# Recommendation-model tower: embedding lookups, pairwise dot products and a three-layer network

A Trainium2 kernel in raw Bass, and a series of changes to it. Each change is traced through the code, then its result is given.

The kernel handles 2048 samples in eight chunks of 256. Sixteen embedding fields are fetched by indirect DMAs on `gpsimd` and transposed on `tensor`; ten fields come from one-hot matmuls against tables split into high and low parts. `scalar` assembles `et`, `tensor` forms per-sample dot products in `g_ps`, and these return as `zt_raw` through DRAM, or for the last chunk through transposes into PSUM (steps A and V). Three layers follow in `m_ps`, and `scalar` sends each row of outputs out. Every engine except `gpsimd`, which issues its gathers in a loop of its own, walks the same list `PLAN`, and counting semaphores order the engines against each other.

## The inputs

The reference program's inputs, by name, type and shape:

~~~text
r_dense_features: float32 [2048, 128]
ids: int32 [2048, 26]
tbl_0: float32 [12500, 128]
tbl_1: float32 [1000, 128]
tbl_2: float32 [1250, 128]
tbl_3: float32 [1000, 128]
tbl_4: float32 [1000, 128]
tbl_5: float32 [1000, 128]
tbl_6: float32 [1000, 128]
tbl_7: float32 [12500, 128]
tbl_8: float32 [12500, 128]
tbl_9: float32 [125000, 128]
tbl_10: float32 [1000, 128]
tbl_11: float32 [1250, 128]
tbl_12: float32 [1000, 128]
tbl_13: float32 [12500, 128]
tbl_14: float32 [1000, 128]
tbl_15: float32 [1250, 128]
tbl_16: float32 [1000, 128]
tbl_17: float32 [1000, 128]
tbl_18: float32 [12500, 128]
tbl_19: float32 [12500, 128]
tbl_20: float32 [1000, 128]
tbl_21: float32 [12500, 128]
tbl_22: float32 [12500, 128]
tbl_23: float32 [1000, 128]
tbl_24: float32 [1250, 128]
tbl_25: float32 [1000, 128]
W_top1: float32 [607, 512]
b_top1: float32 [512]
W_top2: float32 [512, 256]
b_top2: float32 [256]
W_top3: float32 [256, 1]
~~~

## The kernel

This version passes the check below.

~~~python
from contextlib import ExitStack
from itertools import accumulate
import concourse.bass as bass
from concourse import mybir
B, F, D = 2048, 26, 128
H1, H2 = 512, 256
NPAIR = F * (F - 1) // 2
ONE_HOT = (1, 3, 4, 5, 6, 10, 12, 14, 16, 17)
ROWS = 1000
GATHERED = tuple(f for f in range(F) if f not in ONE_HOT)
NO, NG = len(ONE_HOT), len(GATHERED)
COLUMNS = GATHERED + ONE_HOT
CH = 256
NCH = B // CH
TILES = CH // 128
GROUPS = CH // 4
FW = F + 1
KT = 8
KP = ROWS // KT
SPLIT = KP // 16 * 16
TILE_W = 128 * FW
ET_TILES = 3
PHASE = (
    "O5 Z0 Z1 G4 X0 G5 T0 O6 G6 Z2 K0 O7 G7 W0 T1 K1 O8 D0 D1 D2 T2 D3 D4 D5 O9 T3 D6 D7 D8 K2 G0 O0 G1 "
    "M0 G2 T4 Y0 G3 O1 T5 O2 O3 T6 O4 T7").split()
LAST = (
    "O5 Z0 Z1 G4 X0 G5 T0 O6 G6 Z2 K0 O7 G7 W0 T1 K1 O8 D0 D1 D2 T2 D3 D4 D5 O9 T3 D6 D7 D8 K2 G0 T4 G1 "
    "M0 G2 T5 Y0 G3 z0 z1 x0 k0 z2 k1 k2 T6 T7 m0").split()
TAIL = (
    "G4 Y0 G5 G6 x0 G7 A0 A1 A2 A3 V0 A4 A5 z0 V1 A6 z1 k0 V2 z2 k1 k2 m0 y0").split()
AHEAD = 5
G_STEPS = 8
def later(kind, n):
    if kind == "O" and n < AHEAD:
        return 1
    if kind in "ZXKMY":
        return -2
    return -1 if kind in "WDAVZXKMYzxkmy" or kind == "G" and n >= G_STEPS // 2 else 0
PLAN = [(step[0].upper(), p + later(step[0], int(step[1:])), int(step[1:])) for p in range(-1, NCH + 1)
        for step in (PHASE if p < NCH - 1 else LAST if p < NCH else TAIL)
        if 0 <= p + later(step[0], int(step[1:])) < NCH]
SIZES = (4, 4, 4, 4)
FIELD_AT = list(accumulate(SIZES, initial=0))
TR_TABLES = max(SIZES)
TR_HALF = len(SIZES)
TR_SLOTS = TILES * TR_HALF
PAIRS = (NO + 1) // 2
G_BANKS = 4
G_GROUPS = GROUPS // G_BANKS
ID_RING = 2
OH_RING = 12
ROW_RING = 6
STAGES = 5
def ends_pair(n):
    return n % 2 == 1 or n == NO - 1
STARTED = [x for x in PLAN if x[0] == "T" or x[0] == "O" and x[2] % 2 == 0]
SLOT = {x: i for i, x in enumerate(STARTED)}
EMPTIED = {(kind, c, n - n % 2 if kind == "O" else n): i for i, (kind, c, n) in enumerate(
    x for x in PLAN if x[0] == "T" or x[0] == "O" and ends_pair(x[2]))}
BLOCKS = ((6, 4, 0, 0), (14, 4, 0, 80), (10, 4, 1, 0), (0, 2, 1, 64), (22, 2, 1, 116), (24, 2, 1, 124),
          (2, 2, 2, 0), (4, 2, 2, 48), (18, 4, 2, 92))
KZ = 3
ZW = KZ * 128
W_READY = 1 + 2 * (KZ + 2)
BIAS_ROW = ZW - 1
BLOCKS_END = ZW - 4
QUARTERS = 4
ET_BANKS = 4
LANDED = [16 * sum(block[2] == part for block in BLOCKS) for part in range(KZ)]
LAST_GROUPS = (((6, 7, 8, 9), (0,), "A"), ((14, 15, 16, 17), (1,), "V"), ((10, 11, 12, 13), (2,), "A"),
               ((0, 1, 22, 23), (3, 4), "V"), ((24, 25, 2, 3), (5, 6), "V"), ((4, 5), (7,), "A"),
               ((18, 19, 20, 21), (8,), "V"))
LAST_OF_PART = (1, 4, 6)
def z_inputs():
    rows = [-1] * ZW
    for i0, n, part, at in BLOCKS:
        for j in range(i0 + 1, FW):
            for i in range(i0, i0 + n):
                r = part * 128 + at + (j - i0 - 1) * n + i - i0
                if j == F:
                    rows[r] = D + COLUMNS[i]
                elif j > i:
                    a, b = sorted((COLUMNS[i], COLUMNS[j]))
                    rows[r] = D + F + a * (F - 1) - a * (a - 1) // 2 + b - a - 1
    return rows
def rows_use(c, n):
    i = c * TR_SLOTS + n
    landed = sum(16 * SIZES[j % TR_HALF] for j in range(i % ROW_RING, i + 1, ROW_RING))
    return i % ROW_RING, landed
def wait(eng, sem, value):
    if value > 0:
        eng.wait_ge(sem, value)
def dlrm_tower(nc, dense_t, ids_gather, ids_one_hot, tables, w1_dense, w1_z, w2, b2, w3, out):
    f32, f32r, i32 = mybir.dt.float32, mybir.dt.float32r, mybir.dt.int32
    ALU, ACT = mybir.AluOpType, mybir.ActivationFunctionType
    ctx = ExitStack()
    with ctx:
        def sb(name, shape, dt=f32):
            return ctx.enter_context(nc.sbuf_tensor(name, shape, dt))
        def banks(name, n):
            return [ctx.enter_context(nc.psum_tensor(f"{name}{i}", [128, 512], f32)) for i in range(n)]
        def sem(name):
            return ctx.enter_context(nc.semaphore(name))
        ident = sb("ident", [128, 128])
        first_row = sb("first_row", [128, 1])
        table_hi = sb("table_hi", [128, NO, KT, D], f32r)
        table_lo = sb("table_lo", [128, NO, KT, D], f32r)
        idx = sb("idx", [128, NCH * TILES * NG], i32)
        rows = sb("rows", [128, ROW_RING, TR_TABLES, D])
        idb = sb("idb", [128, ID_RING, 2, CH], i32)
        one_hot = sb("one_hot", [128, OH_RING, CH], f32r)
        xt = [sb(f"xt{i}", [128, CH]) for i in range(2)]
        et = sb("et", [128, ET_TILES * TILE_W])
        gram = sb("gram", [128, GROUPS * F])
        zt_raw = sb("zt_raw", [128, KZ, CH])
        x_parts = [sb(f"x_{part}", [128, CH], f32r) for part in ("hi", "lo")]
        zt_parts = [sb(f"zt_{part}", [128, KZ, CH], f32r) for part in ("hi", "lo")]
        h1_parts = [sb(f"h1_{part}", [128, H1 // 128, CH], f32r) for part in ("hi", "lo")]
        h2 = sb("h2", [128, H2 // 128, CH])
        y = h2[0:1, 0, :]
        spare = et[:, (ET_TILES - 1) * TILE_W:]
        raw = sb("raw", [128, 1024])
        W = KT * D
        staging = [spare[:, i * W:(i + 1) * W] for i in range(3)] + [raw[:, 0:W], gram[:, 0:W]]
        table = [staging[n % STAGES].rearrange("p (k d) -> p k d", k=KT) for n in range(NO)]
        flat_h2, flat_z = [t[:, :, :].rearrange("p a b -> p (a b)") for t in (h2, zt_raw)]
        w1_raw = [flat_h2, flat_z[:, 0:H1], raw[:, 0:H1], spare[:, W:W + H1]]
        w1_again = raw[:, H1:2 * H1]
        w2_raw = spare[:, 0:W]
        w1_parts = [sb(f"w1_{part}", [128, 1 + KZ, H1], f32r) for part in ("hi", "lo")]
        w2_parts = [sb(f"w2_{part}", [128, H1 // 128, H2], f32r) for part in ("hi", "lo")]
        w3s = sb("w3s", [128, H2 // 128])
        b2s = sb("b2s", [128, H2 // 128])
        gram_rows = nc.dram_tensor("gram_rows", (F, F, QUARTERS, GROUPS), f32).ap()
        et_ps = banks("et_ps", ET_BANKS)
        g_ps = banks("g_ps", 2)
        m_ps = banks("m_ps", 2)
        idx_in = [sem(f"idx_in{i}") for i in range(2)]
        idb_in = [sem(f"idb_in{i}") for i in range(ID_RING)]
        table_in = [sem(f"table_in{n}") for n in range(NO)]
        xt_in = [sem(f"xt_in{i}") for i in range(2)]
        w_in = [sem(f"w_in{i}") for i in range(KZ + 3)]
        consts = sem("consts")
        table_hi_done = sem("table_hi_done")
        table_lo_done = sem("table_lo_done")
        w_ready = sem("w_ready")
        one_set = sem("one_set")
        z_in = [sem(f"z_in{n}") for n in range(KZ)]
        a_done = sem("a_done")
        a_copied_act = sem("a_copied_act")
        a_copied_dve = sem("a_copied_dve")
        ones_turned = sem("ones_turned")
        v_done = sem("v_done")
        written = sem("written")
        g_cleared = sem("g_cleared")
        rows_in = [sem(f"rows_in{j}") for j in range(ROW_RING)]
        oh_ready = sem("oh_ready")
        oh_used = sem("oh_used")
        t_done = sem("t_done")
        et_copied = sem("et_copied")
        xt_copied = sem("xt_copied")
        g_done = sem("g_done")
        g_copied = sem("g_copied")
        zt_hi_done = sem("zt_hi_done")
        zt_split = sem("zt_split")
        x_hi_done = sem("x_hi_done")
        x_split = sem("x_split")
        x_used = sem("x_used")
        h1_sums = sem("h1_sums")
        h1_hi_done = sem("h1_hi_done")
        h1_split = sem("h1_split")
        h2_sums = sem("h2_sums")
        h2_done = sem("h2_done")
        y_sums = sem("y_sums")
        y_copied = sem("y_copied")
        y_out = sem("y_out")
        waits_apart = sem("waits_apart")
        block = ctx.enter_context(nc.Block())
        def apart(eng):
            eng.sem_inc(waits_apart, 1)
        def et_tile(tile):
            return et[:, tile % ET_TILES * TILE_W:(tile % ET_TILES + 1) * TILE_W]
        def et_fields(tile, f, n):
            return et_tile(tile).rearrange("d (b f) -> d f b", f=FW)[:, f:f + n, :]
        def write_gram(eng, c):
            eng.wait_ge(g_copied, (c + 1) * G_BANKS)
            for part in range(KZ):
                wait(eng, z_in[part], c * LANDED[part])
            for q in range(QUARTERS):
                src = gram[32 * q + 1:32 * q + FW, :].rearrange("j (i g) -> j i g", i=F)
                eng.dma_start(gram_rows[:, :, q, :], src).then_inc(written, 16)
        def read_block(eng, c, n):
            i0, width, part, at = BLOCKS[n]
            eng.wait_ge(written, (c + 1) * 16 * QUARTERS)
            wait(eng, zt_split, c * KZ)
            if part == KZ - 1:
                eng.wait_ge(one_set, 1)
            src = gram_rows[i0:F, i0:i0 + width].rearrange("j i q g -> j i (q g)")
            eng.dma_start(zt_raw[at:at + width * (F - i0), part, :], src).then_inc(z_in[part], 16)
        turned = et_tile(TILES * NCH - 3)[0:GROUPS, 0:QUARTERS * ZW].rearrange("g (q r) -> g q r", q=QUARTERS)
        def last_z(part):
            return (g_ps + et_ps[ET_BANKS - 1:])[part][:, 0:CH]
        def a_copies(name, n):
            return sum(who == name for _, _, who in LAST_GROUPS[:n + 1])
        def await_turned(eng, n):
            wait(eng, a_copied_act, a_copies("A", n))
            wait(eng, a_copied_dve, a_copies("V", n))
        def copy_group(copy, n, done):
            columns, blocks, _ = LAST_GROUPS[n]
            for block in blocks:
                i0, width, part, at = BLOCKS[block]
                src = et_ps[n % ET_BANKS][0:GROUPS, columns.index(i0) * 128:(columns.index(i0) + width) * 128]\
                    .rearrange("g (i q j) -> g q j i", i=width, q=QUARTERS)[:, :, i0 + 1:FW, :]
                rows_at = part * 128 + at
                last = copy(turned[:, :, rows_at:rows_at + width * (F - i0)]
                            .rearrange("g q (j i) -> g q j i", i=width), src)
            last.then_inc(done, 1)
        @block.sync
        def _(sp):
            def load_ids(pair):
                c, i = divmod(pair, PAIRS)
                before, half = divmod(pair - ID_RING, PAIRS)
                wait(sp, oh_ready, (before * NO + min(2 * half + 2, NO)) * KT)
                n = min(2, NO - 2 * i)
                src = ids_one_hot[c:c + 1, 2 * i:2 * i + n, :]
                sp.dma_start(idb[:, pair % ID_RING, 0:n, :], src.broadcast_to([128, n, CH]))\
                    .then_inc(idb_in[pair % ID_RING], 16)
            def load_dense(c):
                wait(sp, xt_copied, c - 1)
                wait(sp, x_split, c - 1)
                sp.dma_start(xt[c % 2][:, :], dense_t[:, c * CH:(c + 1) * CH]).then_inc(xt_in[c % 2], 16)
            first = TILES * NG
            sp.dma_start(idx[:, 0:first], ids_gather[:, 0:first]).then_inc(idx_in[0], 16)
            load_ids(0)
            for n, f in enumerate(ONE_HOT):
                if n >= STAGES:
                    sp.wait_ge(table_lo_done, n - STAGES + 1)
                src = tables[f].rearrange("(p k) d -> p k d", k=KT)
                sp.dma_start(table[n][0:SPLIT], src[0:SPLIT]).then_inc(table_in[n], 16)
                sp.dma_start(table[n][SPLIT:KP], src[SPLIT:KP]).then_inc(table_in[n], 16)
                if n == 1:
                    load_ids(1)
                if n == 4:
                    load_dense(0)
                if n in (5, 7, NO - 1):
                    load_ids({5: 2, 7: 3}.get(n, PAIRS - 1))
            loaded = PAIRS
            sp.dma_start(idx[:, first:], ids_gather[:, first:]).then_inc(idx_in[1], 16)
            load_dense(1)
            sp.wait_ge(table_lo_done, 9)
            sp.dma_start(w1_raw[0], w1_dense[0:D, :]).then_inc(w_in[0], 16)
            sp.dma_start(w1_again, w1_dense[D:, :]).then_inc(w_in[0], 16)
            for k in range(KZ):
                sp.dma_start(w1_raw[1 + k], w1_z[k * 128:(k + 1) * 128, :]).then_inc(w_in[1 + k], 16)
            sp.dma_start(w2_raw.rearrange("p (k n) -> p k n", n=H2), w2.rearrange("(k p) n -> p k n", p=128))\
                .then_inc(w_in[KZ + 1], 16)
            sp.dma_start(b2s[:, :], b2).then_inc(w_in[KZ + 2], 16)
            sp.dma_start(w3s[:, :], w3).then_inc(w_in[KZ + 2], 16)
            for kind, c, n in PLAN:
                if kind == "O" and ends_pair(n):
                    pair = c * PAIRS + n // 2 + ID_RING
                    if loaded <= pair < NCH * PAIRS:
                        load_ids(pair)
                if kind == "O" and n == 6 and 1 <= c < NCH - 1:
                    load_dense(c + 1)
                if kind == "W":
                    write_gram(sp, c)
                if kind == "D":
                    read_block(sp, c, n)
        @block.gpsimd
        def _(pool):
            nc.gpsimd.memset(ident[:, :], 0.0).then_inc(consts, 1)
            nc.gpsimd.iota(first_row[:, :], [[0, 1]], base=0, channel_multiplier=KT,
                           allow_small_or_imprecise_dtypes=True).then_inc(consts, 1)
            pool.wait_ge(consts, 2)
            nc.gpsimd.affine_select(out=ident[:, :], in_=ident[:, :], compare_op=ALU.not_equal, fill=1.0,
                                    base=0, pattern=[[-1, 128]], channel_multiplier=1).then_inc(consts, 1)
            pool.wait_ge(idx_in[0], 16)
            for i in range(NCH * TR_SLOTS):
                if i == TR_SLOTS:
                    pool.wait_ge(idx_in[1], 16)
                wait(pool, t_done, i - ROW_RING + 1)
                apart(pool)
                tile, j = divmod(i, TR_HALF)
                for n in range(SIZES[j]):
                    k = FIELD_AT[j] + n
                    nc.gpsimd.indirect_dma_start(
                        out=rows[:, i % ROW_RING, n, :], out_offset=None, in_=tables[GATHERED[k]],
                        in_offset=bass.IndirectOffsetOnAxis(idx[:, tile * NG + k:tile * NG + k + 1], 0))\
                        .then_inc(rows_in[i % ROW_RING], 16)
        @block.scalar
        def _(act):
            def table_hi_part(n):
                act.wait_ge(table_in[n], 32)
                nc.scalar.copy(table_hi[0:KP, n], table[n][0:KP]).then_inc(table_hi_done, 1)
            for n in range(STAGES):
                table_hi_part(n)
            for kind, c, n in PLAN:
                if kind == "O" and n == 1:
                    wait(act, g_done, (c - 1) * G_BANKS + G_BANKS // 2)
                    if c == 1:
                        act.wait_ge(table_lo_done, NO)
                        act.wait_ge(w_ready, W_READY)
                    act.wait_ge(xt_in[c % 2], (c // 2 + 1) * 16)
                    for t in range(TILES):
                        last = nc.scalar.copy(et_fields(TILES * c + t, F, 1)[:, 0, :].rearrange("d (q g) -> d q g", q=4),
                                              xt[c % 2][:, :].rearrange("d (q t g) -> d t q g", q=4, t=TILES)[:, t])
                    last.then_inc(xt_copied, 1)
                if kind == "O" and ends_pair(n):
                    act.wait_ge(oh_used, (c * NO + n + 1) * KT)
                    held = n % 2 + 1
                    src = et_ps[SLOT["O", c, n - n % 2] % ET_BANKS][:, 0:held * CH]\
                        .rearrange("d (f t b) -> d t f b", f=held, t=TILES)
                    for t in range(TILES):
                        last = nc.scalar.copy(et_fields(TILES * c + t, NG + n - n % 2, held), src[:, t])
                    last.then_inc(et_copied, 1)
                if kind == "O" and c == 0 and n + STAGES < NO:
                    table_hi_part(n + STAGES)
                if kind == "T":
                    act.wait_ge(t_done, c * TR_SLOTS + n + 1)
                    tile, j = divmod(c * TR_SLOTS + n, TR_HALF)
                    src = et_ps[SLOT["T", c, n] % ET_BANKS][:, 0:SIZES[j] * 128]
                    nc.scalar.copy(et_fields(tile, FIELD_AT[j], SIZES[j]),
                                   src.rearrange("d (f b) -> d f b", f=SIZES[j])).then_inc(et_copied, 1)
                if kind == "G" and n % 2 == 1:
                    bank = n // 2
                    act.wait_ge(g_done, c * G_BANKS + bank + 1)
                    if c == 0 and n == 1:
                        act.wait_ge(table_lo_done, NO)
                    if c > 0 and n == 1:
                        act.wait_ge(written, c * 16 * QUARTERS)
                    dst = gram[:, :].rearrange("p (f g) -> p g f", f=F)[:, bank * G_GROUPS:(bank + 1) * G_GROUPS, :]
                    src = g_ps[bank % 2][:, 0:G_GROUPS * F].rearrange("p (g f) -> p g f", f=F)
                    nc.scalar.copy(dst, src).then_inc(g_copied, 1)
                if kind == "A" and LAST_GROUPS[n][2] == "A":
                    act.wait_ge(a_done, n + 1)
                    copy_group(nc.scalar.copy, n, a_copied_act)
                if kind == "Z":
                    if c == NCH - 1:
                        act.wait_ge(v_done, n + 1)
                    else:
                        act.wait_ge(z_in[n], (c + 1) * LANDED[n])
                    if c == 0:
                        act.wait_ge(w_ready, W_READY)
                    wait(act, h1_sums, 2 * c)
                    src = last_z(n) if c == NCH - 1 else zt_raw[:, n, :]
                    nc.scalar.copy(zt_parts[0][:, n, :], src).then_inc(zt_hi_done, 1)
                if kind == "K" and n == KZ - 1:
                    if c == 0:
                        act.wait_ge(w_ready, W_READY)
                        act.wait_ge(w_in[KZ + 2], 32)
                    wait(act, h2_sums, c)
                    for half in range(2):
                        act.wait_ge(h1_sums, 2 * c + half + 1)
                        nc.scalar.activation(h1_parts[0][:, 2 * half:2 * half + 2, :],
                                             m_ps[half][:, :].rearrange("p (m b) -> p m b", m=2), ACT.Relu)\
                            .then_inc(h1_hi_done, 1)
                if kind == "M":
                    act.wait_ge(h2_sums, c + 1)
                    wait(act, y_out, c * 16)
                    for m in range(2):
                        last = nc.scalar.activation(h2[:, m, :], m_ps[0][:, m * CH:(m + 1) * CH], ACT.Relu,
                                                    bias=b2s[:, m:m + 1])
                    last.then_inc(h2_done, 1)
                if kind == "Y":
                    act.wait_ge(y_sums, c + 1)
                    nc.scalar.copy(y, m_ps[1][0:1, 0:CH]).then_inc(y_copied, 1)
                    act.wait_ge(y_copied, c + 1)
                    act.dma_start(out[:, c * CH:(c + 1) * CH], y).then_inc(y_out, 16)
            act.wait_ge(y_out, NCH * 16)
        @block.vector
        def _(dve):
            for bank in g_ps:
                nc.vector.memset(bank[:, 0:G_GROUPS * F], 0.0).then_inc(g_cleared, 1)
            def split_parts(parts, src, hi_done, count, done):
                hi, lo = parts
                nc.vector.tensor_copy(hi, src).then_inc(hi_done, 1)
                dve.wait_ge(hi_done, count)
                nc.vector.tensor_tensor(lo, src, hi.bitcast(f32), ALU.subtract).then_inc(done, 1)
            def table_lo_part(n):
                dve.wait_ge(table_hi_done, n + 1)
                nc.vector.tensor_tensor(table_lo[0:KP, n], table[n][0:KP], table_hi[0:KP, n].bitcast(f32),
                                        ALU.subtract).then_inc(table_lo_done, 1)
            def build(unit):
                c, n = divmod(unit, NO)
                pair = c * PAIRS + n // 2
                if n % 2 == 0:
                    dve.wait_ge(idb_in[pair % ID_RING], (pair // ID_RING + 1) * 16)
                for k in range(KT):
                    at = unit * KT + k
                    wait(dve, oh_used, at - OH_RING + 1)
                    nc.vector.tensor_scalar(one_hot[0:KP, at % OH_RING, :], idb[0:KP, pair % ID_RING, n % 2, :],
                                            first_row[0:KP, 0:1], float(k), ALU.subtract, ALU.is_equal)\
                        .then_inc(oh_ready, 1)
                if unit + 1 < NO:
                    table_lo_part(unit + 1)
            def split_x(c):
                wait(dve, x_used, c)
                dve.wait_ge(xt_in[c % 2], (c // 2 + 1) * 16)
                split_parts([t[:, :] for t in x_parts], xt[c % 2][:, :], x_hi_done, c + 1, x_split)
            def split_weights(k):
                if k == 0:
                    dve.wait_ge(w_in[0], 32)
                    nc.vector.tensor_tensor(w1_raw[0], w1_raw[0], w1_again, ALU.add).then_inc(w_ready, 1)
                    dve.wait_ge(w_ready, 1)
                else:
                    dve.wait_ge(w_in[k], 16)
                if k <= KZ:
                    split_parts([t[:, k, :] for t in w1_parts], w1_raw[k], w_ready, 2 * k + 2, w_ready)
                else:
                    split_parts([t[:, :, :] for t in w2_parts], w2_raw.rearrange("p (k n) -> p k n", n=H2),
                                w_ready, 2 * k + 2, w_ready)
            nc.vector.memset(zt_raw[96:128, KZ - 1, :], 1.0).then_inc(one_set, 1)
            dve.wait_ge(consts, 3)
            table_lo_part(0)
            build(0)
            for kind, c, n in PLAN:
                if kind == "O" and c * NO + n + 1 < NCH * NO:
                    build(c * NO + n + 1)
                if kind == "G" and c == 0 and n < 4:
                    for k in ((0, 1), (2,), (3,), (4,))[n]:
                        split_weights(k)
                if kind == "G" and c == 0 and n == G_STEPS - 1:
                    split_x(0)
                if kind == "K" and n == 0 and c + 1 < NCH:
                    split_x(c + 1)
                if kind == "Z":
                    dve.wait_ge(zt_hi_done, c * KZ + n + 1)
                    src = last_z(n) if c == NCH - 1 else zt_raw[:, n, :]
                    nc.vector.tensor_tensor(zt_parts[1][:, n, :], src, zt_parts[0][:, n, :].bitcast(f32),
                                            ALU.subtract).then_inc(zt_split, 1)
                if kind == "A" and n == 0:
                    dve.wait_ge(a_done, 1)
                    nc.vector.memset(turned[:, :, BLOCKS_END:ZW], 1.0).then_inc(ones_turned, 1)
                if kind == "A" and LAST_GROUPS[n][2] == "V":
                    dve.wait_ge(a_done, n + 1)
                    copy_group(nc.vector.tensor_copy, n, a_copied_dve)
                if kind == "K" and n == KZ - 1:
                    for half in range(2):
                        dve.wait_ge(h1_hi_done, 2 * c + half + 1)
                        hi, lo = [t[:, 2 * half:2 * half + 2, :] for t in h1_parts]
                        nc.vector.scalar_tensor_tensor(lo, m_ps[half][:, :].rearrange("p (m b) -> p m b", m=2), 0.0,
                                                       hi.bitcast(f32), ALU.max, ALU.subtract).then_inc(h1_split, 1)
        @block.tensor
        def _(pe):
            pe.wait_ge(consts, 3)
            def first_layer(c, k):
                for m in range(4):
                    for a, b in ((0, 0), (1, 0), (0, 1)):
                        rhs = zt_parts[b][:, k - 1, :] if k else x_parts[b][:, :]
                        last = nc.tensor.matmul(m_ps[m // 2][:, m % 2 * CH:(m % 2 + 1) * CH],
                                                w1_parts[a][:, k, m * 128:(m + 1) * 128], rhs,
                                                start=k == m % 2 == 0 and (a, b) == (0, 0),
                                                stop=k == KZ and m % 2 == 1 and (a, b) == (0, 1))
                    if k == KZ and m % 2 == 1:
                        last.then_inc(h1_sums, 1)
                if k == 0:
                    last.then_inc(x_used, 1)
            for kind, c, n in PLAN:
                if (kind == "T" or kind == "O" and n % 2 == 0) and SLOT[kind, c, n] >= ET_BANKS:
                    pe.wait_ge(et_copied, EMPTIED[STARTED[SLOT[kind, c, n] - ET_BANKS]] + 1)
                if kind == "T":
                    place, landed = rows_use(c, n)
                    ps = et_ps[SLOT["T", c, n] % ET_BANKS]
                    pe.wait_ge(rows_in[place], landed)
                    for k in range(SIZES[n % TR_HALF]):
                        last = nc.tensor.transpose(ps[:, k * 128:(k + 1) * 128], rows[:, place, k, :], ident[:, :])
                    last.then_inc(t_done, 1)
                if kind == "O":
                    ps = et_ps[SLOT["O", c, n - n % 2] % ET_BANKS]
                    for k in range(KT):
                        at = (c * NO + n) * KT + k
                        pe.wait_ge(oh_ready, at + 1)
                        for part in (table_hi, table_lo):
                            last = nc.tensor.matmul(ps[:, n % 2 * CH:(n % 2 + 1) * CH], part[0:KP, n, k, :],
                                                    one_hot[0:KP, at % OH_RING, :], start=k == 0 and part is table_hi,
                                                    stop=k == KT - 1 and part is table_lo)
                        last.then_inc(oh_used, 1)
                if kind == "G":
                    bank = n // 2
                    if c == 0 and n == 0:
                        pe.wait_ge(g_cleared, 2)
                    if n % (G_STEPS // 2) == 0:
                        slot = (n // (G_STEPS // 2) + 1) * TR_HALF - 1
                        pe.wait_ge(et_copied, max(EMPTIED["T", c, slot], EMPTIED["O", c, (NO - 1) // 2 * 2]) + 1)
                        pe.wait_ge(xt_copied, c + 1)
                    if n % 2 == 0:
                        wait(pe, g_copied, c * G_BANKS + bank - 1)
                    e = et_tile(TILES * c + n // (G_STEPS // 2))
                    for i in range(GROUPS // G_STEPS):
                        grp = n * GROUPS // G_STEPS + i
                        for q in range(4):
                            at, col = (32 * q + grp % 32) * FW, grp % G_GROUPS * F
                            last = nc.tensor.matmul(g_ps[bank % 2][32 * q:32 * q + FW, col:col + F], e[:, at:at + FW],
                                                    e[:, at:at + F], start=True, stop=True)
                    if n % 2 == 1:
                        last.then_inc(g_done, 1)
                if kind == "A":
                    pe.wait_ge(g_copied, NCH * G_BANKS)
                    if n >= ET_BANKS:
                        await_turned(pe, n - ET_BANKS)
                    for k, i in enumerate(LAST_GROUPS[n][0]):
                        last = nc.tensor.transpose(et_ps[n % ET_BANKS][0:GROUPS, k * 128:(k + 1) * 128],
                                                   gram[:, i * GROUPS:(i + 1) * GROUPS], ident[:, :])
                    last.then_inc(a_done, 1)
                if kind == "V":
                    await_turned(pe, LAST_OF_PART[n])
                    if n == KZ - 1:
                        pe.wait_ge(ones_turned, 1)
                    for q in range(QUARTERS):
                        last = nc.tensor.transpose(last_z(n)[:, q * GROUPS:(q + 1) * GROUPS],
                                                   turned[:, q, n * 128:(n + 1) * 128], ident[0:GROUPS, 0:GROUPS])
                    last.then_inc(v_done, 1)
                if kind == "X":
                    if c == 0:
                        pe.wait_ge(w_ready, W_READY)
                    pe.wait_ge(x_split, c + 1)
                    wait(pe, h1_split, 2 * c)
                    wait(pe, y_copied, c)
                    first_layer(c, 0)
                if kind == "K":
                    pe.wait_ge(zt_split, c * KZ + n + 1)
                    first_layer(c, n + 1)
                if kind == "M":
                    for m in range(2):
                        for k in range(4):
                            if m == 0 and k == 0:
                                pe.wait_ge(h1_split, 2 * c + 1)
                            if m == 0 and k == 2:
                                pe.wait_ge(h1_split, 2 * c + 2)
                            for a, b in ((0, 0), (1, 0), (0, 1)):
                                last = nc.tensor.matmul(m_ps[0][:, m * CH:(m + 1) * CH],
                                                        w2_parts[a][:, k, m * 128:(m + 1) * 128],
                                                        h1_parts[b][:, k, :],
                                                        start=k == 0 and (a, b) == (0, 0),
                                                        stop=k == 3 and (a, b) == (0, 1))
                    last.then_inc(h2_sums, 1)
                if kind == "Y":
                    pe.wait_ge(h2_done, c + 1)
                    for k in range(H2 // 128):
                        last = nc.tensor.matmul(m_ps[1][0:1, 0:CH], w3s[:, k:k + 1], h2[:, k, :],
                                                start=k == 0, stop=k == H2 // 128 - 1)
                    last.then_inc(y_sums, 1)
def kernel(**inputs):
    import numpy as np
    import concourse.bacc as bacc
    from concourse.bass_utils import run_bass_kernel_spmd
    nc = bacc.Bacc("TRN2", target_bir_lowering=False, num_devices=1)
    arrays = {}
    def give(name, a):
        a = np.ascontiguousarray(a)
        arrays[name] = a
        return nc.dram_tensor(name, a.shape, mybir.dt.from_np(a.dtype), kind="ExternalInput").ap()
    ids = np.asarray(inputs["ids"])
    gather = ids[:, list(GATHERED)].reshape(NCH, QUARTERS, TILES, 32, NG).transpose(1, 3, 0, 2, 4)\
        .reshape(128, NCH * TILES * NG)
    one_hot = ids[:, list(ONE_HOT)].reshape(NCH, QUARTERS, TILES, 32, NO).transpose(0, 4, 2, 1, 3).reshape(NCH, NO, CH)
    w1 = np.asarray(inputs["W_top1"])
    z_rows = np.array(z_inputs())
    w1_z = np.zeros((ZW, H1), w1.dtype)
    w1_z[z_rows >= 0] = w1[z_rows[z_rows >= 0]]
    w1_z[BIAS_ROW] = np.asarray(inputs["b_top1"])
    args = [
        give("dense_t", np.asarray(inputs["r_dense_features"]).T),
        give("ids_gather", gather),
        give("ids_one_hot", one_hot),
        [give(f"tbl_{f}_in", np.asarray(inputs[f"tbl_{f}"])) for f in range(F)],
        give("w1_dense", np.concatenate([w1[:D], w1[D + F + NPAIR:]])),
        give("w1_z", w1_z),
        give("w2", np.asarray(inputs["W_top2"])),
        give("b2", np.asarray(inputs["b_top2"]).reshape(H2 // 128, 128).T),
        give("w3", np.asarray(inputs["W_top3"]).reshape(H2 // 128, 128).T),
    ]
    out = nc.dram_tensor("out", (1, B), mybir.dt.float32, kind="ExternalOutput").ap()
    dlrm_tower(nc, *args, out)
    r = run_bass_kernel_spmd(nc, [arrays], core_ids=[0])
    return r.results[0]["out"].reshape(B, 1)
~~~

## The check

Each version is built for the chip and then run in the instruction-level simulator with its race detector on. The run must end, and the outputs must be finite and agree with the reference within bounds. A version can fail by a data race (a PSUM bank conflict among them), a semaphore race, a deadlock, NaN or inf, wrong values, a read of memory that it has not written, or a refusal by the build. The simulator fills memory that was never written with NaN and refuses most reads of bytes that still belong to an earlier tile.

## Change 1, to the kernel above

~~~diff
--- before.py
+++ after.py
@@ -5,7 +5,7 @@
 B, F, D = 2048, 26, 128
 H1, H2 = 512, 256
 NPAIR = F * (F - 1) // 2
-ONE_HOT = (1, 3, 4, 5, 6, 10, 12, 14, 16, 17)
+ONE_HOT = (1, 3, 4, 5, 6, 10, 12, 14, 16)
 ROWS = 1000
 GATHERED = tuple(f for f in range(F) if f not in ONE_HOT)
 NO, NG = len(ONE_HOT), len(GATHERED)
@@ -21,14 +21,14 @@
 TILE_W = 128 * FW
 ET_TILES = 3
 PHASE = (
-    "O5 Z0 Z1 G4 X0 G5 T0 O6 G6 Z2 K0 O7 G7 W0 T1 K1 O8 D0 D1 D2 T2 D3 D4 D5 O9 T3 D6 D7 D8 K2 G0 O0 G1 "
-    "M0 G2 T4 Y0 G3 O1 T5 O2 O3 T6 O4 T7").split()
+    "O4 Z0 Z1 G4 X0 G5 T0 O5 G6 Z2 K0 T1 G7 W0 O6 K1 T2 O7 D0 D1 D2 T3 D3 D4 D5 O8 T4 D6 D7 D8 K2 G0 O0 "
+    "G1 M0 G2 T5 Y0 G3 T6 O1 T7 O2 T8 O3 T9").split()
 LAST = (
-    "O5 Z0 Z1 G4 X0 G5 T0 O6 G6 Z2 K0 O7 G7 W0 T1 K1 O8 D0 D1 D2 T2 D3 D4 D5 O9 T3 D6 D7 D8 K2 G0 T4 G1 "
-    "M0 G2 T5 Y0 G3 z0 z1 x0 k0 z2 k1 k2 T6 T7 m0").split()
+    "O4 Z0 Z1 G4 X0 G5 T0 O5 G6 Z2 K0 T1 G7 W0 O6 K1 T2 O7 D0 D1 D2 T3 D3 D4 D5 O8 T4 D6 D7 D8 K2 G0 T5 "
+    "G1 M0 G2 T6 Y0 G3 z0 z1 x0 k0 T7 z2 k1 k2 T8 m0 y0 T9").split()
 TAIL = (
-    "G4 Y0 G5 G6 x0 G7 A0 A1 A2 A3 V0 A4 A5 z0 V1 A6 z1 k0 V2 z2 k1 k2 m0 y0").split()
-AHEAD = 5
+    "G4 G5 x0 G6 G7 A0 A1 A2 A3 V0 A4 A5 z0 V1 A6 V2 z1 k0 z2 k1 k2 m0 y0").split()
+AHEAD = 4
 G_STEPS = 8
 def later(kind, n):
     if kind == "O" and n < AHEAD:
@@ -39,7 +39,7 @@
 PLAN = [(step[0].upper(), p + later(step[0], int(step[1:])), int(step[1:])) for p in range(-1, NCH + 1)
         for step in (PHASE if p < NCH - 1 else LAST if p < NCH else TAIL)
         if 0 <= p + later(step[0], int(step[1:])) < NCH]
-SIZES = (4, 4, 4, 4)
+SIZES = (4, 4, 3, 3, 3)
 FIELD_AT = list(accumulate(SIZES, initial=0))
 TR_TABLES = max(SIZES)
 TR_HALF = len(SIZES)
@@ -48,9 +48,9 @@
 G_BANKS = 4
 G_GROUPS = GROUPS // G_BANKS
 ID_RING = 2
-OH_RING = 12
+OH_RING = 14
 ROW_RING = 6
-STAGES = 5
+STAGES = 6
 def ends_pair(n):
     return n % 2 == 1 or n == NO - 1
 STARTED = [x for x in PLAN if x[0] == "T" or x[0] == "O" and x[2] % 2 == 0]
@@ -119,14 +119,14 @@
         h2 = sb("h2", [128, H2 // 128, CH])
         y = h2[0:1, 0, :]
         spare = et[:, (ET_TILES - 1) * TILE_W:]
-        raw = sb("raw", [128, 1024])
+        raw = sb("raw", [128, 2560])
         W = KT * D
-        staging = [spare[:, i * W:(i + 1) * W] for i in range(3)] + [raw[:, 0:W], gram[:, 0:W]]
+        staging = [spare[:, i * W:(i + 1) * W] for i in range(3)] + [raw[:, 0:W], raw[:, W:2 * W], gram[:, 0:W]]
         table = [staging[n % STAGES].rearrange("p (k d) -> p k d", k=KT) for n in range(NO)]
         flat_h2, flat_z = [t[:, :, :].rearrange("p a b -> p (a b)") for t in (h2, zt_raw)]
-        w1_raw = [flat_h2, flat_z[:, 0:H1], raw[:, 0:H1], spare[:, W:W + H1]]
-        w1_again = raw[:, H1:2 * H1]
-        w2_raw = spare[:, 0:W]
+        w1_raw = [flat_h2, flat_z[:, 0:H1], raw[:, 0:H1], raw[:, H1:2 * H1]]
+        w1_again = raw[:, 2 * H1:3 * H1]
+        w2_raw = raw[:, 3 * H1:5 * H1]
         w1_parts = [sb(f"w1_{part}", [128, 1 + KZ, H1], f32r) for part in ("hi", "lo")]
         w2_parts = [sb(f"w2_{part}", [128, H1 // 128, H2], f32r) for part in ("hi", "lo")]
         w3s = sb("w3s", [128, H2 // 128])
@@ -199,7 +199,7 @@
             eng.dma_start(zt_raw[at:at + width * (F - i0), part, :], src).then_inc(z_in[part], 16)
         turned = et_tile(TILES * NCH - 3)[0:GROUPS, 0:QUARTERS * ZW].rearrange("g (q r) -> g q r", q=QUARTERS)
         def last_z(part):
-            return (g_ps + et_ps[ET_BANKS - 1:])[part][:, 0:CH]
+            return g_ps[part // 2][:, part % 2 * CH:(part % 2 + 1) * CH]
         def a_copies(name, n):
             return sum(who == name for _, _, who in LAST_GROUPS[:n + 1])
         def await_turned(eng, n):
@@ -247,7 +247,7 @@
             loaded = PAIRS
             sp.dma_start(idx[:, first:], ids_gather[:, first:]).then_inc(idx_in[1], 16)
             load_dense(1)
-            sp.wait_ge(table_lo_done, 9)
+            sp.wait_ge(table_lo_done, 5)
             sp.dma_start(w1_raw[0], w1_dense[0:D, :]).then_inc(w_in[0], 16)
             sp.dma_start(w1_again, w1_dense[D:, :]).then_inc(w_in[0], 16)
             for k in range(KZ):
@@ -300,7 +300,6 @@
                     wait(act, g_done, (c - 1) * G_BANKS + G_BANKS // 2)
                     if c == 1:
                         act.wait_ge(table_lo_done, NO)
-                        act.wait_ge(w_ready, W_READY)
                     act.wait_ge(xt_in[c % 2], (c // 2 + 1) * 16)
                     for t in range(TILES):
                         last = nc.scalar.copy(et_fields(TILES * c + t, F, 1)[:, 0, :].rearrange("d (q g) -> d q g", q=4),
@@ -417,9 +416,8 @@
             for kind, c, n in PLAN:
                 if kind == "O" and c * NO + n + 1 < NCH * NO:
                     build(c * NO + n + 1)
-                if kind == "G" and c == 0 and n < 4:
-                    for k in ((0, 1), (2,), (3,), (4,))[n]:
-                        split_weights(k)
+                    if c == 1 and n < KZ + 2:
+                        split_weights(n)
                 if kind == "G" and c == 0 and n == G_STEPS - 1:
                     split_x(0)
                 if kind == "K" and n == 0 and c + 1 < NCH:
~~~

This change moves one field from one-hot to gathered, enlarges `raw` for staging, splits weights during the second chunk, reorders the final steps, and packs `last_z` into halves of `g_ps`. Two things are to be checked: whether `read_block` overwrites `zt_raw` only after `split_weights` has read `w1_raw[1]`, and whether V1's transposes into `g_ps[0]` stay apart from the z0 reads of that bank.

`w1_raw[1]` is `flat_z[:, 0:H1]`, parts 0 and 1 of `zt_raw`. For chunk 0, `read_block` needs `written` at 64, hence `g_copied` at 4, which `scalar` raises at G7. Before G7, `scalar` passes O5 of chunk 1 with `oh_used` at (9 + 6) * 8 = 120, so unit 14 is built. `vector` builds it after `split_weights(3)`, whose wait for `w_ready` at 8 covers increments 4 and 5, the reads of `w1_raw[1]`. This place holds.

`last_z(0)` and `last_z(1)` are columns 0:256 and 256:512 of `g_ps[0]`, one bank. `scalar` walks A0, A2, A5, z0, and z0 needs only `v_done` at 1 and `h1_sums` at 14. V1 waits for `a_copied_act` at 2, given by A2, and `a_copied_dve` at 3, given by A4. Neither follows z0, so V1 can write while `scalar` reads; the Trainium skill's page "PSUM — Partial Sum Buffer" counts disjoint columns of one bank as a collision. The z0 subtraction on `vector` is exposed too, but it waits for `zt_hi_done`, so the copy is met first.

Verdict: it fails with a data race.

Result: the version failed with a data race.

~~~text
PsumBankConflict: PSUM bank conflict (core 0): PE WRITE(g_ps0) and the earlier Activation READ(g_ps0) both use PSUM bank 4, partitions 0-31, and nothing orders them: the earlier instruction is Activation instruction #284 and engine PE is only synchronized with Activation instructions through #282. Two engines may not access one 2048-byte PSUM bank within the same 32-partition quadrant at the same time, reads included and whether or not their bytes overlap (here partitions 0-127 on Activation and 0-127 on PE): the bank is one single-ported RAM per partition and the hardware does not arbitrate. On trn2 the NEFF runs to completion and NRT reports TRAINIUM_NC_ERROR_TYPE_PSUM_COLLISION (NRT_EXEC_COMPLETED_WITH_ERR, code 1004), a colliding read can return corrupted data and a colliding Activation or DVE write is mostly dropped; measured for every pairing of a PE write, an Activation read or write and a DVE read or write in one block, clean across quadrants and across banks. Order the two with a semaphore wait, or put them on different banks. (neuron-cc's scheduler fences such pairs, in a pass concourse does not run; Tile serializes the accesses to each PSUM bank.)
[cut]
~~~

## Change 2, to the kernel above

~~~diff
--- before.py
+++ after.py
@@ -5,7 +5,7 @@
 B, F, D = 2048, 26, 128
 H1, H2 = 512, 256
 NPAIR = F * (F - 1) // 2
-ONE_HOT = (1, 3, 4, 5, 6, 10, 12, 14, 16, 17)
+ONE_HOT = (1, 3, 4, 5, 6, 10, 12, 14, 16)
 ROWS = 1000
 GATHERED = tuple(f for f in range(F) if f not in ONE_HOT)
 NO, NG = len(ONE_HOT), len(GATHERED)
@@ -21,14 +21,14 @@
 TILE_W = 128 * FW
 ET_TILES = 3
 PHASE = (
-    "O5 Z0 Z1 G4 X0 G5 T0 O6 G6 Z2 K0 O7 G7 W0 T1 K1 O8 D0 D1 D2 T2 D3 D4 D5 O9 T3 D6 D7 D8 K2 G0 O0 G1 "
-    "M0 G2 T4 Y0 G3 O1 T5 O2 O3 T6 O4 T7").split()
+    "O4 Z0 Z1 G4 X0 G5 T0 O5 G6 Z2 K0 T1 G7 W0 O6 K1 T2 O7 D0 D1 D2 T3 D3 D4 D5 O8 T4 D6 D7 D8 K2 G0 O0 "
+    "G1 M0 G2 T5 Y0 G3 T6 O1 T7 O2 T8 O3 T9").split()
 LAST = (
-    "O5 Z0 Z1 G4 X0 G5 T0 O6 G6 Z2 K0 O7 G7 W0 T1 K1 O8 D0 D1 D2 T2 D3 D4 D5 O9 T3 D6 D7 D8 K2 G0 T4 G1 "
-    "M0 G2 T5 Y0 G3 z0 z1 x0 k0 z2 k1 k2 T6 T7 m0").split()
+    "O4 Z0 Z1 G4 X0 G5 T0 O5 G6 Z2 K0 T1 G7 W0 O6 K1 T2 O7 D0 D1 D2 T3 D3 D4 D5 O8 T4 D6 D7 D8 K2 G0 T5 "
+    "G1 M0 G2 T6 Y0 G3 z0 z1 x0 k0 T7 z2 k1 k2 T8 m0 y0 T9").split()
 TAIL = (
-    "G4 Y0 G5 G6 x0 G7 A0 A1 A2 A3 V0 A4 A5 z0 V1 A6 z1 k0 V2 z2 k1 k2 m0 y0").split()
-AHEAD = 5
+    "G4 G5 x0 G6 G7 A0 A1 A2 A3 V0 A4 A5 z0 V1 A6 V2 z1 k0 z2 k1 k2 m0 y0").split()
+AHEAD = 4
 G_STEPS = 8
 def later(kind, n):
     if kind == "O" and n < AHEAD:
@@ -39,7 +39,7 @@
 PLAN = [(step[0].upper(), p + later(step[0], int(step[1:])), int(step[1:])) for p in range(-1, NCH + 1)
         for step in (PHASE if p < NCH - 1 else LAST if p < NCH else TAIL)
         if 0 <= p + later(step[0], int(step[1:])) < NCH]
-SIZES = (4, 4, 4, 4)
+SIZES = (4, 4, 3, 3, 3)
 FIELD_AT = list(accumulate(SIZES, initial=0))
 TR_TABLES = max(SIZES)
 TR_HALF = len(SIZES)
@@ -48,9 +48,9 @@
 G_BANKS = 4
 G_GROUPS = GROUPS // G_BANKS
 ID_RING = 2
-OH_RING = 12
+OH_RING = 14
 ROW_RING = 6
-STAGES = 5
+STAGES = 6
 def ends_pair(n):
     return n % 2 == 1 or n == NO - 1
 STARTED = [x for x in PLAN if x[0] == "T" or x[0] == "O" and x[2] % 2 == 0]
@@ -119,14 +119,14 @@
         h2 = sb("h2", [128, H2 // 128, CH])
         y = h2[0:1, 0, :]
         spare = et[:, (ET_TILES - 1) * TILE_W:]
-        raw = sb("raw", [128, 1024])
+        raw = sb("raw", [128, 2560])
         W = KT * D
-        staging = [spare[:, i * W:(i + 1) * W] for i in range(3)] + [raw[:, 0:W], gram[:, 0:W]]
+        staging = [spare[:, i * W:(i + 1) * W] for i in range(3)] + [raw[:, 0:W], raw[:, W:2 * W], gram[:, 0:W]]
         table = [staging[n % STAGES].rearrange("p (k d) -> p k d", k=KT) for n in range(NO)]
         flat_h2, flat_z = [t[:, :, :].rearrange("p a b -> p (a b)") for t in (h2, zt_raw)]
-        w1_raw = [flat_h2, flat_z[:, 0:H1], raw[:, 0:H1], spare[:, W:W + H1]]
-        w1_again = raw[:, H1:2 * H1]
-        w2_raw = spare[:, 0:W]
+        w1_raw = [flat_h2, flat_z[:, 0:H1], raw[:, 0:H1], raw[:, H1:2 * H1]]
+        w1_again = raw[:, 2 * H1:3 * H1]
+        w2_raw = raw[:, 3 * H1:5 * H1]
         w1_parts = [sb(f"w1_{part}", [128, 1 + KZ, H1], f32r) for part in ("hi", "lo")]
         w2_parts = [sb(f"w2_{part}", [128, H1 // 128, H2], f32r) for part in ("hi", "lo")]
         w3s = sb("w3s", [128, H2 // 128])
@@ -247,7 +247,7 @@
             loaded = PAIRS
             sp.dma_start(idx[:, first:], ids_gather[:, first:]).then_inc(idx_in[1], 16)
             load_dense(1)
-            sp.wait_ge(table_lo_done, 9)
+            sp.wait_ge(table_lo_done, 5)
             sp.dma_start(w1_raw[0], w1_dense[0:D, :]).then_inc(w_in[0], 16)
             sp.dma_start(w1_again, w1_dense[D:, :]).then_inc(w_in[0], 16)
             for k in range(KZ):
@@ -300,7 +300,6 @@
                     wait(act, g_done, (c - 1) * G_BANKS + G_BANKS // 2)
                     if c == 1:
                         act.wait_ge(table_lo_done, NO)
-                        act.wait_ge(w_ready, W_READY)
                     act.wait_ge(xt_in[c % 2], (c // 2 + 1) * 16)
                     for t in range(TILES):
                         last = nc.scalar.copy(et_fields(TILES * c + t, F, 1)[:, 0, :].rearrange("d (q g) -> d q g", q=4),
@@ -417,9 +416,8 @@
             for kind, c, n in PLAN:
                 if kind == "O" and c * NO + n + 1 < NCH * NO:
                     build(c * NO + n + 1)
-                if kind == "G" and c == 0 and n < 4:
-                    for k in ((0, 1), (2,), (3,), (4,))[n]:
-                        split_weights(k)
+                    if c == 1 and n < KZ + 2:
+                        split_weights(n)
                 if kind == "G" and c == 0 and n == G_STEPS - 1:
                     split_x(0)
                 if kind == "K" and n == 0 and c + 1 < NCH:
~~~

This change moves one field from one-hot to gathered, enlarges `raw` for table and weight staging, splits weights during the second chunk, and reorders the final steps. Two things are to be checked: whether `table_lo_done` at 5 covers every table read from the `raw` bytes that weights overwrite, and whether `read_block` writes `zt_raw` only after `split_weights` has read `w1_raw[1]` without the dropped `w_ready` wait.

With `NO` = 9 and `STAGES` = 6, only tables 3 and 4 are staged in `raw`, in columns 0:1024 and 1024:2048; table 5 uses `gram` and tables 6 to 8 return to `spare`. `vector` raises `table_lo_done` once per table, in order, each time after `dve.wait_ge(table_hi_done, n + 1)`. The count 5 therefore covers the `scalar` copy and the `vector` subtraction of both tables before any weight lands in `raw`.

The weights no longer lie in `spare`, so the dropped wait has nothing to guard there. `w1_raw[1]` lies in parts 0 and 1 of `zt_raw`. `read_block` for chunk 0 needs `written` at 64, which needs `g_copied` at 4, raised by `scalar` at G7. Ahead of G7, `scalar` passes O5 of chunk 1, waiting for `oh_used` at (9 + 6) * 8 = 120, so `tensor` has consumed unit 14. `vector` issues `build(14)` after `split_weights(3)`, which waits for `w_ready` at 8; increments 4 and 5 are the two reads of `w1_raw[1]`. The block reads come after both. In the reordered tail, V2 still waits through `await_turned(pe, 6)` for group 3's copy out of `et_ps[3]`, and x0 still waits for `y_copied` at 7, from y0 in `LAST`.

Verdict: it passes the check.

Result: the version passed the check.

## Change 3, on top of change 2

~~~diff
--- before.py
+++ after.py
@@ -25,9 +25,9 @@
     "G1 M0 G2 T5 Y0 G3 T6 O1 T7 O2 T8 O3 T9").split()
 LAST = (
     "O4 Z0 Z1 G4 X0 G5 T0 O5 G6 Z2 K0 T1 G7 W0 O6 K1 T2 O7 D0 D1 D2 T3 D3 D4 D5 O8 T4 D6 D7 D8 K2 G0 T5 "
-    "G1 M0 G2 T6 Y0 G3 z0 z1 x0 k0 T7 z2 k1 k2 T8 m0 y0 T9").split()
+    "G1 M0 G2 T6 Y0 G3 z0 z1 x0 k0 T7 z2 k1 k2 T8 T9 m0").split()
 TAIL = (
-    "G4 G5 x0 G6 G7 A0 A1 A2 A3 V0 A4 A5 z0 V1 A6 V2 z1 k0 z2 k1 k2 m0 y0").split()
+    "G4 Y0 G5 G6 x0 G7 A0 A1 A2 A3 V0 A4 A5 z0 V1 A6 V2 z1 k0 z2 k1 k2 m0 y0").split()
 AHEAD = 4
 G_STEPS = 8
 def later(kind, n):
~~~

This change moves T9 ahead of m0 in `LAST` and shifts the second-to-last chunk's output step from the end of `LAST` to just after G4 in `TAIL`. Two things are to be checked: whether `y_copied` orders the read of `m_ps[1]` before x0 rewrites that bank, and whether the waits of `tensor` and `scalar` in the new order form no cycle.

`Y0` in `TAIL` is chunk 6, as y0 in `LAST` was in the version it starts from. Its matmuls write `m_ps[1]` and raise `y_sums` to 7; `scalar` waits for 7, copies the row out and raises `y_copied` to 7. x0 in `TAIL` is chunk 7, and `wait(pe, y_copied, c)` asks for 7 before `first_layer(c, 0)` writes the bank. The read is finished by then.

Both engines now walk k2, T8, T9, m0, G4, Y0, G5, G6, x0. T9 on `tensor` needs the bank that T5's copy emptied. m0 needs `h1_split` at 14, fed by `scalar` at k2. `scalar` reaches its m0 after T9's copy and needs `h2_sums` at 7, raised before G4, and `y_out` at 96, from chunk 5. G4 needs T9's `et_copied` and `g_copied` at 29, from G1. Y0 needs `h2_done` at 7, from m0; G6 needs `g_copied` at 30, from G3. Each of these waits is served by an earlier step of the list or by `tensor` in the same step, so no circle closes.

Verdict: it passes the check.

Result: the version passed the check.

## Change 4, to the kernel above

~~~diff
--- before.py
+++ after.py
@@ -27,7 +27,7 @@
     "O5 Z0 Z1 G4 X0 G5 T0 O6 G6 Z2 K0 O7 G7 W0 T1 K1 O8 D0 D1 D2 T2 D3 D4 D5 O9 T3 D6 D7 D8 K2 G0 T4 G1 "
     "M0 G2 T5 Y0 G3 z0 z1 x0 k0 z2 k1 k2 T6 T7 m0").split()
 TAIL = (
-    "G4 Y0 G5 G6 x0 G7 A0 A1 A2 A3 V0 A4 A5 z0 V1 A6 z1 k0 V2 z2 k1 k2 m0 y0").split()
+    "G4 Y0 G5 G6 x0 G7 A0 A1 A2 A3 V0 A4 A5 z0 V1 A6 V2 z1 k0 z2 k1 k2 m0 y0").split()
 AHEAD = 5
 G_STEPS = 8
 def later(kind, n):
~~~

This change moves V2 in `TAIL` to directly after A6, ahead of z1 and k0. Two things are to be checked: whether `await_turned` ensures that the copy of group 3 out of `et_ps[3]` has finished before V2 writes that bank, and whether the last group copies V2 waits for can complete without any step now placed behind V2.

`last_z(2)` is `et_ps[3]`. Group n is transposed into `et_ps[n % ET_BANKS]`, so of the seven groups only group 3 uses that bank; groups 4, 5 and 6 use banks 0, 1 and 2. V2 calls `await_turned(pe, 6)`, which asks for `a_copied_act` at 3 (groups 0, 2, 5) and `a_copied_dve` at 4 (groups 1, 3, 4, 6). `vector` raises its count in that order, and group 3's increment sits on the second of its two copies. At 4, the bank has been read out.

Group 5's copy on `scalar` needs `a_done` at 6, from A5. Group 6's copy on `vector` needs `a_done` at 7, from A6, directly ahead of V2. Before it `vector` runs the z0 subtraction, which needs `zt_hi_done` at 22 from `scalar`; that copy needs `v_done` at 1, from V0, and `h1_sums` at 14, from chunk 6. A6 itself needs `g_copied` at 32 and the copies of groups 0 to 2. All of these stand ahead of V2, and z1 and k0 supply none of them.

Verdict: it passes the check.

Result: the version passed the check.

## Change 5, on top of change 4

~~~diff
--- before.py
+++ after.py
@@ -25,9 +25,9 @@
     "M0 G2 T4 Y0 G3 O1 T5 O2 O3 T6 O4 T7").split()
 LAST = (
     "O5 Z0 Z1 G4 X0 G5 T0 O6 G6 Z2 K0 O7 G7 W0 T1 K1 O8 D0 D1 D2 T2 D3 D4 D5 O9 T3 D6 D7 D8 K2 G0 T4 G1 "
-    "M0 G2 T5 Y0 G3 z0 z1 x0 k0 z2 k1 k2 T6 T7 m0").split()
+    "M0 G2 T5 Y0 G3 z0 z1 x0 k0 z2 k1 k2 T6 m0 y0 T7").split()
 TAIL = (
-    "G4 Y0 G5 G6 x0 G7 A0 A1 A2 A3 V0 A4 A5 z0 V1 A6 V2 z1 k0 z2 k1 k2 m0 y0").split()
+    "G4 G5 x0 G6 G7 A0 A1 A2 A3 V0 A4 A5 z0 V1 A6 V2 z1 k0 z2 k1 k2 m0 y0").split()
 AHEAD = 5
 G_STEPS = 8
 def later(kind, n):
@@ -199,7 +199,7 @@
             eng.dma_start(zt_raw[at:at + width * (F - i0), part, :], src).then_inc(z_in[part], 16)
         turned = et_tile(TILES * NCH - 3)[0:GROUPS, 0:QUARTERS * ZW].rearrange("g (q r) -> g q r", q=QUARTERS)
         def last_z(part):
-            return (g_ps + et_ps[ET_BANKS - 1:])[part][:, 0:CH]
+            return g_ps[part // 2][:, part % 2 * CH:(part % 2 + 1) * CH]
         def a_copies(name, n):
             return sum(who == name for _, _, who in LAST_GROUPS[:n + 1])
         def await_turned(eng, n):
~~~

This change puts the second-to-last chunk's output step before T7 in `LAST`, reorders the start of `TAIL`, and places the three `last_z` parts in halves of the two `g_ps` banks. Two things are to be checked: whether y0 has released `m_ps[1]` through `y_copied` before x0 writes it, and whether V1's writes to `g_ps[0]` cannot coincide with the z0 reads of that bank.

y0 in `LAST` is chunk 6: `tensor` raises `y_sums` to 7, `scalar` copies `m_ps[1][0:1, 0:CH]` out and raises `y_copied` to 7. x0 in `TAIL` is chunk 7 and its `wait(pe, y_copied, c)` asks for 7. The bank is released before `first_layer` writes it, so this place holds.

`last_z(0)` is `g_ps[0][:, 0:256]` and `last_z(1)` is `g_ps[0][:, 256:512]`: one bank, all 128 partitions. After V0, `tensor` issues A4, A5 and V1. V1's `await_turned(pe, 4)` asks for `a_copied_act` at 2 and `a_copied_dve` at 3. `scalar` reaches 2 at A2, then still has A5 and the z0 copy ahead; z0 asks for `v_done` at 1 and `h1_sums` at 14. Neither side waits for the other, so V1 can write `g_ps[0]` during the z0 read, a collision by the Trainium skill's page "PSUM — Partial Sum Buffer".

The z0 subtraction on `vector` follows its third group copy and is unprotected as well. It waits for `zt_hi_done` from the copy, so the `scalar` read is met first.

Verdict: it fails with a data race.

Result: the version failed with a data race.

~~~text
PsumBankConflict: PSUM bank conflict (core 0): PE WRITE(g_ps0) and the earlier Activation READ(g_ps0) both use PSUM bank 4, partitions 0-31, and nothing orders them: the earlier instruction is Activation instruction #269 and engine PE is only synchronized with Activation instructions through #267. Two engines may not access one 2048-byte PSUM bank within the same 32-partition quadrant at the same time, reads included and whether or not their bytes overlap (here partitions 0-127 on Activation and 0-127 on PE): the bank is one single-ported RAM per partition and the hardware does not arbitrate. On trn2 the NEFF runs to completion and NRT reports TRAINIUM_NC_ERROR_TYPE_PSUM_COLLISION (NRT_EXEC_COMPLETED_WITH_ERR, code 1004), a colliding read can return corrupted data and a colliding Activation or DVE write is mostly dropped; measured for every pairing of a PE write, an Activation read or write and a DVE read or write in one block, clean across quadrants and across banks. Order the two with a semaphore wait, or put them on different banks. (neuron-cc's scheduler fences such pairs, in a pass concourse does not run; Tile serializes the accesses to each PSUM bank.)
[cut]
~~~
